# A change to a kernel

A Trainium2 kernel in raw Bass. Each change is traced through the code before it is run; then its result is given, and at the end why.

## The inputs

From the reference program:

~~~python
kernel_name = 'mk_gnn_preln_d4_gnn_r16_8eb32e'
~~~

The reference program's inputs, by name, type and shape:

~~~text
x: float32 [3125, 256]
src: int32 [103125]
dst: int32 [103125]
edge_type_64: int32 [103125]
edge_type_8: int32 [103125]
node_type_4: int32 [3125]
L0_gnn_k_linears: float32 [4, 256, 256]
L0_gnn_q_linears: float32 [4, 256, 256]
L0_gnn_v_linears: float32 [4, 256, 256]
L0_gnn_a_linears: float32 [4, 256, 256]
L0_gnn_relation_att: float32 [8, 4, 64, 64]
L0_gnn_relation_msg: float32 [8, 4, 64, 64]
L0_gnn_relation_pri: float32 [8, 4]
L0_gnn_skip: float32 [4]
L1_gnn_weight: float32 [256, 256]
L1_gnn_attn_l: float32 [4, 64]
L1_gnn_attn_r: float32 [4, 64]
L2_gnn_W_gc: float32 [256, 256]
L2_gnn_b_gc: float32 [256]
L2_gnn_W_res: float32 [256, 256]
L2_gnn_b_res: float32 [256]
L2_gnn_Wg: float32 [256, 64]
L2_gnn_bg: float32 [64]
L2_gnn_w1: float32 [64, 256, 512]
L2_gnn_b1: float32 [64, 512]
L2_gnn_w2: float32 [64, 512, 256]
L2_gnn_b2: float32 [64, 256]
L2_gnn_gamma: float32 [256]
L2_gnn_beta: float32 [256]
L3_gnn_query_emb: float32 [256]
L3_gnn_Wq: float32 [256, 256]
L3_gnn_bq: float32 [256]
L3_gnn_Wk: float32 [256, 256]
L3_gnn_bk: float32 [256]
L3_gnn_Wv: float32 [256, 256]
L3_gnn_bv: float32 [256]
L3_gnn_rel_w: float32 [64, 64]
L3_gnn_Wo: float32 [256, 256]
L3_gnn_bo: float32 [256]
L3_gnn_gamma: float32 [256]
L3_gnn_beta: float32 [256]
~~~

## The kernel

This version passes the check below. Parts that the changes do not touch are left out, as marked.

~~~python
import concourse.bass as bass
from concourse import mybir
from contextlib import ExitStack, contextmanager
F32, BF16, I32, U32 = mybir.dt.float32, mybir.dt.bfloat16, mybir.dt.int32, mybir.dt.uint32
ALU, ACT, AX = mybir.AluOpType, mybir.ActivationFunctionType, mybir.AxisListType
P = 128
N, E, D = 3125, 103125, 256
H, DK = 4, 64
NT, R8, R64 = 4, 8, 64
NB = -(-N // P)
NBP = NB + 1
NP = NBP * P
# ... lines 13 to 26 left out
EX, HID, CAP = 64, 512, 1024
NTILE = N * 2 // P + EX
SLOTS = NTILE * P
# ... lines 30 to 55 left out
def rows(t, start, count=P):
    return t[bass.ds(start, count), :]
def at_least(eng, sem, count):
    if not isinstance(count, int) or count > 0:
# ... lines 60 to 64 left out
def run_ahead(eng, times, body):
    body(0, True)
    with eng.Fori(1, times - 1) as i:
        body(snap(eng, i + 0), True)
    body(times - 1, False)
def snap(eng, v):
    return v if isinstance(v, int) else eng.snap(v)
# ... lines 72 to 91 left out
def layer0_nodes(nc, A, T, K):
    with Stage(nc, "l0n") as S:
# ... lines 94 to 159 left out
        w_in, ra_in, rk_ps, rk_done = S.sem("w_in"), S.sem("ra_in"), S.sem("rk_ps"), S.sem("rk_done")
# ... lines 161 to 178 left out
        def _(sp):
# ... lines 180 to 198 left out
            for w, a in ((wq, "q"), (wk, "k"), (wv, "v")):
                sp.dma_start(w[:, :, :, :].rearrange("p t c n -> p (t c) n"),
                             A[f"L0_gnn_{a}_linears"].rearrange("t (c p) n -> p (t c) n", p=P)).then_inc(w_in, 16)
# ... lines 202 to 205 left out
            def load(i):
                for u in range(2):
                    at_least(sp, x_used[u], i)
                    r = snap(sp, (2 * i + u) * P)
                    sp.dma_start(x[:, u, :], rows(T["x0"], r)).then_inc(x_in[u], 16)
                    sp.dma_start(mk[:, u, :], rows(T["tmask"], r)).then_inc(x_in[u], 16)
            def step(i, more):
                n = snap(sp, i + 1)
                if more:
                    load(n)
                for u in range(2):
                    r = snap(sp, (2 * i + u) * P)
# ... lines 218 to 220 left out
                    sp.dma_start(rows(T["q0"], r), q3[:, u, :, :].rearrange("p j n -> p (j n)")).then_inc(tab_out[u], 16)
                    sp.dma_start(rows(T["table0"].rearrange("(n r) c -> n (r c)", r=R8), r),
# ... lines 223 to 227 left out
            sp.dma_start(T["xslot"][0:SLOTS, :].rearrange("(b p) n -> p b n", p=P), zero[:, :].unsqueeze(1).to_broadcast([P, NTILE, D])).then_inc(stored, 16)
# ... lines 229 to 232 left out
            with sp.Fori(2, STEPS - 1) as i:
                step(snap(sp, i + 0), True)
# ... lines 235 to 240 left out
        def _(pool):
# ... lines 242 to 267 left out
            for i in range(NI):
                e0 = pool.value_load(K["items"][0:1, 0, i:i + 1], min_val=0, max_val=E)
                pool.dma_start(K["recs"][:, i, :, :].rearrange("p g c -> p (g c)"),
                               T["rec"][bass.ds(e0, EW), :].rearrange("(p g) c -> p (g c)", g=G)).then_inc(recs_in, 16)
            pool.wait_ge(recs_in, 16 * (NI + 1))
        @block.vector
        def _(dve):
# ... lines 275 to 376 left out
            def onehots(k):
                at_least(dve, oh_used, k)
                c0 = snap(dve, k * (HS * HG))
                for c in range(HS):
                    for out, w, v in ((ohl, P, lof), (ohh, NBP, hif)):
                        last = dve.tensor_tensor(out[c].rearrange("p (g k) -> p g k", g=HG), K["iota"][0:EC, 0:w].unsqueeze(1).to_broadcast([EC, HG, w]),
                                                 v[:, bass.ds(c0 + c * HG, HG)].unsqueeze(2).to_broadcast([EC, HG, w]), ALU.is_equal)
                last.then_inc(oh_built, 1)
            def masked(i):
                for u in range(2):
                    dve.wait_ge(x_in[u], snap(dve, (i + 1) * 32))
                    normalise(nc, dve, x[:, u, :], st[:, u, :], mv[:, u, :], h[:, u, :], var_ready[u], root_ready[u], snap(dve, i + 1))
# ... lines 389 to 393 left out
            def step(i, more):
                n = snap(dve, i + 1)
                if more:
                    masked(n)
                for u in range(2):
                    at_least(dve, tab_out[u], snap(dve, i * 32))
# ... lines 400 to 414 left out
            with dve.Fori(FIRST, STEPS - 1) as i:
                step(snap(dve, i + 0), True)
                onehots(snap(dve, i - (FIRST - 1)))
# ... lines 418 to 423 left out
        def _(pe):
# ... lines 425 to 430 left out
            pe.wait_ge(w_in, 48)
            pe.wait_ge(rk_done, 2)
            def turn_rows(i):
                for u in range(2):
                    pe.wait_ge(hm_ready[u], snap(pe, i + 1))
                    at_least(pe, hT_ready, snap(pe, 2 * i + u))
# ... lines 437 to 439 left out
            def step(i, more):
                n = snap(pe, i + 1)
                pe.wait_ge(hT_ready, snap(pe, 2 * i + 2))
# ... lines 443 to 454 left out
                for u in range(2):
                    for c in range(8):
                        k, j, hh = c // 4, c // 2 % 2, c % 2
                        at_least(pe, big_out, snap(pe, i * 16 + (u * 8 + c - 1)))
# ... lines 459 to 472 left out
            def degrees(k):
                pe.wait_ge(oh_built, snap(pe, k + 1))
# ... lines 475 to 486 left out
            with pe.Fori(FIRST, STEPS - 1) as i:
                step(snap(pe, i + 0), True)
                degrees(snap(pe, i - FIRST))
# ... lines 490 to 493 left out
        def _(act):
            def roots(i):
                for u in range(2):
                    root(nc, act, mv[:, u, :], K["eps"], var_ready[u], root_ready[u], snap(act, i + 1))
            def turned(i):
                for u in range(2):
                    act.wait_ge(t_ps[u], snap(act, i + 1))
                    act.activation(hT[:, :, u, :], pT[:, :, :], ACT.Copy).then_inc(hT_ready, 1)
            def step(i, more):
                n = snap(act, i + 1)
# ... lines 504 to 512 left out
                for u in range(2):
                    at_least(act, tab_out[u], snap(act, i * 32))
                    for c in range(8):
                        k, hd = c // 4, c % 4
                        act.wait_ge(big_ps, snap(act, i * 16 + (u * 8 + c + 1)))
                        act.activation(tab[:, u, :, k, hd * DK:(hd + 1) * DK], pB[c % 2][:, :, :], ACT.Copy).then_inc(big_out, 1)
                    act.wait_ge(big_out, snap(act, i * 16 + (u * 8 + 8)))
# ... lines 520 to 528 left out
def attention_items(nc, name, table, ridx, q, agg, T, K, rel=None):
    with Stage(nc, name) as S:
# ... lines 531 to 588 left out
        def live(m):
            return 0 <= m < NBT
        @block.sync
        def _(sp):
# ... lines 593 to 610 left out
            def load_queries(n):
                b0 = sp.value_load(K["items"][0:1, 1, n:n + 1], min_val=0, max_val=NB * P)
                if n >= QS:
                    sp.wait_ge(qe_ps, n - QS + 1)
                sp.dma_start(qb[:, n % QS, :, :].rearrange("p j n -> p (j n)"), q[bass.ds(b0, P), :]).then_inc(q_in[n % QS], 16)
            def store(n):
                b0 = sp.value_load(K["items"][0:1, 1, n:n + 1], min_val=0, max_val=NB * P)
                ends = sp.value_load(K["items"][0:1, 5, n:n + 1], min_val=0, max_val=1)
                sp.wait_ge(item_done, n + 1)
                sp.dma_start(agg[bass.ds(b0, P), :], acc[:, n % BI, :, :].rearrange("p h c -> p (h c)"), cond=ends).then_inc(stored[n % BI], 16)
            load_rows(0)
            load_queries(0)
            if first:
                for h in range(H):
                    sp.dma_start(K["pen"][bass.ds(h, BI * G, H), :, 1:P + 1], T["drow"].rearrange("(m k) p -> k m p", k=BI * G)).then_inc(pen_in, 16)
# ... lines 626 to 636 left out
        def _(pool):
# ... lines 638 to 647 left out
            for n in range(NI):
# ... lines 649 to 651 left out
                for g in range(G):
                    pool.indirect_dma_start(kv[:, n % SK, g, :], None, table[:, :],
                                            bass.IndirectOffsetOnAxis(ap=K["recs"][:, n, g, ridx:ridx + 1], axis=0)).then_inc(kv_ready[n % SK], 16)
        @block.vector
        def _(dve):
# ... lines 657 to 755 left out
            for t in range(-BI, NI + BI):
# ... lines 757 to 765 left out
                if live(m) and j == 1:
# ... lines 767 to 770 left out
                if live(m) and j == 1:
# ... lines 772 to 775 left out
                if live(m) and j == 0:
                    run_max(m)
                if live(m) and j == 1:
# ... lines 779 to 781 left out
                if live(m) and j == 0:
                    run_ends(m)
                if live(m) and j == 1:
# ... lines 785 to 795 left out
        def _(pe):
# ... lines 797 to 864 left out
            for t in range(-BI, NI + BI):
                m, j = divmod(t, BI)
                n = t + BI
                if live(m) and j == 0:
                    turn_scores(m)
                if live(m) and j == 1:
# ... lines 871 to 873 left out
                if live(m) and j == 0:
# ... lines 875 to 879 left out
        def _(act):
# ... lines 881 to 917 left out
            for t in range(0, NI + 1):
                m, j = divmod(t, BI)
                y = t - 1
                if live(m) and j == 1:
# ... lines 922 to 925 left out
                if live(m) and j == 0:
# ... lines 927 to 929 left out
def layer12_nodes(nc, A, T, K, M):
    WX = D + 2 * H
    with Stage(nc, "l12n") as S:
# ... lines 933 to 978 left out
        def _(sp):
# ... lines 980 to 985 left out
            for t in range(NBP):
                sp.wait_ge(tb_ready, t + 1)
                sp.dma_start(rows(T["table1"], t * P), tb[:, t % TB, :]).then_inc(tb_out[t % TB], 16)
                sp.dma_start(rows(T["tablel"], t * P), tb[:, t % TB, D:D + H]).then_inc(tb_out[t % TB], 16)
# ... lines 990 to 998 left out
        def _(pool):
# ... lines 1000 to 1002 left out
            for t in range(NBP):
                j = t // GW
                pool.indirect_dma_start(gd[:, t, :], None, T["table1"][:, :], bass.IndirectOffsetOnAxis(ap=di[:, t:t + 1], axis=0)).then_inc(g_in[j], 16)
                pool.indirect_dma_start(gs[:, t, :], None, T["tablel"][:, :], bass.IndirectOffsetOnAxis(ap=si[:, t:t + 1], axis=0)).then_inc(g_in[j], 16)
# ... lines 1007 to 1203 left out
def sum_items(nc, name, table, A, T, K, M):
    with Stage(nc, name) as S:
# ... lines 1206 to 1220 left out
        def _(pool):
# ... lines 1222 to 1225 left out
            for i in range(NI):
# ... lines 1227 to 1229 left out
                for g in range(G):
                    pool.indirect_dma_start(row[:, s, g, 0:D], None, table[:, :],
                                            bass.IndirectOffsetOnAxis(ap=idx[:, i, g:g + 1], axis=0)).then_inc(row_ready[s], 16)
# ... lines 1233 to 1274 left out
        def _(act):
            for i in range(NI):
                s, n = turn(i)
                b = act.value_load(K["items"][0:1, 2, i:i + 1], min_val=0, max_val=NB)
# ... lines 1279 to 1281 left out
                last = act.activation(all_agg[:, bass.ds(b, 1), :].rearrange("p b c -> p (b c)"), acc[:, s, :], ACT.Copy)
                last.then_inc(filed[s], 1)
        @block.sync
        def _(sp):
# ... lines 1286 to 1290 left out
            sp.dma_start(M["bg"][:, :], A["L2_gnn_bg"].rearrange("(o n) -> o n", o=1).to_broadcast([P, EX])).then_inc(next_in, 16)
            sp.wait_ge(next_in, 16 * 6)
def route(nc, A, T, K, M):
    with Stage(nc, "gate") as S:
# ... lines 1295 to 1299 left out
        lg = S.sb("lg", [P, NBP, EX])
        v8 = S.sb("v8", [P, NBP, 8])
        i8 = S.sb("i8", [P, NBP, 8], U32)
        live = S.sb("live", [P, NBP])
# ... lines 1304 to 1307 left out
        oh = S.sb("oh", [P, 2, EX, NBP], BF16)
        picked = S.sb("picked", [P, EX, NBP])
        again = S.sb("again", [P, EX, NBP])
        upto = S.sb("upto", [P, EX, NBP], BF16)
        before = S.sb("before", [P, P], BF16)
        ones = S.sb("ones", [P, P], BF16)
        ps = S.sb("ps", [P, EX, NBP])
        pr = S.sb("pr", [P, 2, EX, NBP])
# ... lines 1316 to 1322 left out
        to = S.sb("to", [P, NBP, 2], I32)
        cc = S.sb("cc", [EX, 1])
        s8 = S.sb("s8", [EX, CAP // P])
        nt = S.sb("nt", [EX, 1])
        ts = S.sb("ts", [EX, 2])
        dg = S.sb("dg", [EX, EX])
        ji = S.sb("ji", [EX, NTILE], I32)
        jf = S.sb("jf", [EX, NTILE])
        s8i = S.sb("s8i", [EX, CAP // P], I32)
        sr = S.sb("sr", [P, EX])
        tf = S.sb("tf", [1, 2, NTILE])
        EB = EX // 4
# ... lines 1335 to 1347 left out
        def _(pool):
# ... lines 1349 to 1351 left out
            pool.iota(ji[:, :], pattern=[[1, NTILE]], base=0, channel_multiplier=0)
# ... lines 1353 to 1358 left out
            for t in range(NBP):
                for k in range(2):
                    pool.indirect_dma_start(T["xslot"][:, :], bass.IndirectOffsetOnAxis(ap=to[:, t, k:k + 1], axis=0), xx[:, t, :], None).then_inc(sent, 16)
            pool.wait_ge(sent, 16 * 2 * NBP)
        @block.vector
        def _(dve):
            dve.tensor_scalar(rd[:, :], agg[:, :, D], 1.0, None, ALU.max).then_inc(clipped, 1)
            dve.tensor_tensor(bias[:, 0, :], bias[:, 0, :], bias[:, 1, :], ALU.add)
            dve.tensor_reduce(live[:, :], K["mask"][:, :, 0, :], AX.X, ALU.add)
# ... lines 1368 to 1378 left out
            def logits(t):
                dve.wait_ge(l_ps, t + 1)
                dve.tensor_tensor(lg[:, t, :], pL[t % 2][:, 0:EX], bg[:, :], ALU.add).then_inc(lg_ready, 1)
# ... lines 1382 to 1399 left out
            alive = live[:, :].unsqueeze(2).to_broadcast([P, NBP, 2])
# ... lines 1401 to 1404 left out
            for k in range(2):
                last = dve.tensor_tensor(oh[:, k, :, :], K["iota"][:, 0:EX].unsqueeze(2).to_broadcast([P, EX, NBP]),
                                         ef[:, :, k].unsqueeze(1).to_broadcast([P, EX, NBP]), ALU.is_equal)
# ... lines 1408 to 1418 left out
            dve.tensor_scalar(cc[:, :], pCount[0:EX, 0:1], float(CAP), None, ALU.min)
# ... lines 1420 to 1423 left out
            dve.tensor_copy(ts[:, 0:1], pFirst[0:EX, 0:1])
            dve.drain()
            dve.tensor_tensor(ts[:, 1:2], ts[:, 0:1], nt[:, :], ALU.add)
            dve.tensor_scalar(dg[:, :], K["ident"][0:EX, 0:EX], ts[:, 0:1], float(FAR), ALU.mult, ALU.mult)
# ... lines 1428 to 1431 left out
            dve.tensor_copy(sr[:, :], pBase[:, 0:EX])
            dve.tensor_scalar(tf[:, 0, :], pTiles[0:1, 0:NTILE], float(EX - 1), None, ALU.min)
            dve.tensor_scalar(tf[:, 1, :], pTiles[0:1, 0:NTILE], float(EX), None, ALU.is_lt)
            dve.drain()
            dve.tensor_copy(K["tiles"][:, :, :], tf[:, :, :])
# ... lines 1437 to 1442 left out
            dve.tensor_tensor(pr[:, :, :, :], oh[:, :, :, :], ps[:, :, :].unsqueeze(1).to_broadcast([P, 2, EX, NBP]), ALU.mult)
# ... lines 1444 to 1476 left out
        @block.scalar
        def _(act):
            act.wait_ge(clipped, 1)
            act.activation(rd[:, :], rd[:, :], ACT.Sqrt).then_inc(rooted, 1)
            def turned(t):
                act.wait_ge(t_ps, t + 1)
                if t >= 2:
                    act.wait_ge(xx_ps, t - 1)
                act.activation(mT[:, t % 2, :, :].rearrange("p c k -> p (c k)"), pT[t % 2][:, :], ACT.Copy).then_inc(mT_ready, 1)
            def turned_xx(t):
                act.wait_ge(t2_ps, t + 1)
                if t >= 2:
                    act.wait_ge(l_ps, t - 1)
                act.activation(xT[:, t % 2, :, :].rearrange("p c k -> p (c k)"), pT2[t % 2][:, 0:2 * P], ACT.Copy).then_inc(xT_ready, 1)
            for t in range(NBP + 2):
                if t < NBP:
                    turned(t)
                if 0 <= t - 2 < NBP:
                    turned_xx(t - 2)
            act.wait_ge(dv_ready, 1)
            act.activation(ev[:, :], dv[:, :], ACT.Exp).then_inc(ev_ready, 1)
        @block.tensor
        def _(pe):
            def turn(t):
                pe.wait_ge(mh_ready, t + 1)
                if t >= 2:
                    pe.wait_ge(mT_ready, t - 1)
                for c in range(4):
                    x = mh[:, t % 2, c * P:(c + 1) * P] if c < 2 else h2[:, t, (c - 2) * P:(c - 1) * P]
                    last = pe.transpose(pT[t % 2][:, c * P:(c + 1) * P], x, K["ident"][:, :])
                last.then_inc(t_ps, 1)
            def residual(t):
                pe.wait_ge(mT_ready, t + 1)
                if t >= 2:
                    pe.wait_ge(xx_ready, t - 1)
                for c in range(4):
                    last = pe.matmul(pXX[t % 2][:, 0:D], mT[:, t % 2, c, :], w[:, c, :], start=(c == 0), stop=(c == 3))
                last.then_inc(xx_ps, 1)
            def turn_xx(t):
                pe.wait_ge(xx_ready, t + 1)
                if t >= 2:
                    pe.wait_ge(xT_ready, t - 1)
                for c in range(2):
                    last = pe.transpose(pT2[t % 2][:, c * P:(c + 1) * P], xx[:, t, c * P:(c + 1) * P], K["ident"][:, :])
                last.then_inc(t2_ps, 1)
            def logits(t):
                pe.wait_ge(xT_ready, t + 1)
                if t >= 2:
                    pe.wait_ge(lg_ready, t - 1)
                for c in range(2):
                    last = pe.matmul(pL[t % 2][:, 0:EX], xT[:, t % 2, c, :], wg[:, c, :], start=(c == 0), stop=(c == 1))
                last.then_inc(l_ps, 1)
            for t in range(NBP + 3):
                if t < NBP:
                    turn(t)
                if 0 <= t - 1 < NBP:
                    residual(t - 1)
                if 0 <= t - 2 < NBP:
                    turn_xx(t - 2)
                if 0 <= t - 3 < NBP:
                    logits(t - 3)
            pe.wait_ge(bf_ready, 1)
            pe.wait_ge(consts, 1)
            pe.wait_ge(upto_ready, 1)
            pe.matmul(pCount[0:EX, 0:1], upto[:, :, NBP - 1], ones[:, 0:1], start=True, stop=True).then_inc(count_ps, 1)
            flat = lambda a: a.rearrange("p e t -> p (e t)")
            pe.wait_ge(lg_ready, NBP)
            for b in range(4):
                out = wide[:, b, 0:EB * NBP]
                e = slice(b * EB, (b + 1) * EB)
                pe.matmul(out, before[:, :], flat(oh[:, 0, e, :]), start=True, stop=False)
                pe.matmul(out, before[:, :], flat(oh[:, 1, e, :]), start=False, stop=False)
                last = pe.matmul(out, ones[:, :], flat(upto[:, e, :]), start=False, stop=True)
            last.then_inc(rank_ps, 1)
            pe.wait_ge(nt_ready, 1)
            pe.matmul(pFirst[0:EX, 0:1], K["upper"][0:EX, 0:EX], nt[:, :], start=True, stop=True).then_inc(first_ps, 1)
            pe.wait_ge(dg_ready, 1)
            pe.matmul(pBase[:, 0:EX], K["ones"][0:EX, :], dg[:, :], start=True, stop=True)
            pe.matmul(pTiles[0:1, 0:NTILE], K["ones"][0:EX, 0:1], jf[:, :], start=True, stop=True).then_inc(base_ps, 1)
def experts(nc, A, T, K):
# ... lines 1557 to 1562 stand in the diff
        b2 = S.sb("b2", [P, U, D])
        x = S.sb("x", [P, U, D])
        xT = S.sb("xT", [P, U, 2, P])
        b1T = S.sb("b1T", [P, U, HC])
        h1 = S.sb("h1", [P, U, HC, P])
        y = S.sb("y", [P, U, D])
        zero = S.sb("zero", [P, D])
        pX = [S.ps(f"pX{u}", [P, 4, P]) for u in range(2)]
        pH = [S.ps(f"pH{u}", [P, HC, P]) for u in range(2)]
        pY = [S.ps(f"pY{u}", [P, 512]) for u in range(2)]
        w_in, stored = S.sems_of("w_in", U), S.sems_of("stored", U)
        x_ps, xT_ready, h_ps, h_ready, y_ps, y_ready = (S.sem(k) for k in ("x_ps", "xT_ready", "h_ps", "h_ready", "y_ps", "y_ready"))
        turn, zeroed, dump = S.sem("turn"), S.sem("zeroed"), S.sem("dump")
        block = S.block()
        def need(eng, sem, i, u):
            at_least(eng, sem, snap(eng, i * U + (u + 1)))
        @block.sync
        def _(sp):
# ... lines 1581 to 1600 stand in the diff
                    if not (isinstance(i, int) and i == NTILE // U - 1):
                        load(i + 1, u)
            step(0)
            with sp.Fori(1, NTILE // U - 1) as i:
                step(i)
            step(NTILE // U - 1)
            sp.wait_ge(dump, 16)
            for u in range(U):
                sp.wait_ge(stored[u], 16 * (NTILE // U))
        @block.gpsimd
        def _(pool):
            pool.memset(zero[:, :], 0.0).then_inc(zeroed, 1)
        @block.tensor
        def _(pe):
            def turn_rows(i, u):
                pe.wait_ge(w_in[u], snap(pe, (i + 1) * 80))
                need(pe, xT_ready, *((i, u - 2) if u >= 2 else (i - 1, u + U - 2)))
                for c in range(2):
                    pe.transpose(pX[u % 2][:, c, :], x[:, u, bass.ds(c, P, 2)], K["ident"][:, :])
                pe.transpose(pX[u % 2][:, 2, 0:HC], b1[:, u, :], K["ident"][0:HC, 0:HC]).then_inc(x_ps, 1)
            def hidden(i, u):
                need(pe, xT_ready, i, u)
                need(pe, h_ready, *((i, u - 2) if u >= 2 else (i - 1, u + U - 2)))
                for m in range(HC):
                    for c in range(2):
                        last = pe.matmul(pH[u % 2][:, m, :], w1[:, u, c, m * P:(m + 1) * P], xT[:, u, c, :], start=(c == 0), stop=(c == 1))
                last.then_inc(h_ps, 1)
            def result(i, u):
                need(pe, h_ready, i, u)
                need(pe, y_ready, *((i, u - 2) if u >= 2 else (i - 1, u + U - 2)))
                for m in range(HC):
                    last = pe.matmul(pY[u % 2][:, 0:D], h1[:, u, m, :], w2[:, u, m, :], start=(m == 0), stop=(m == HC - 1))
                last.then_inc(y_ps, 1)
            def step(i):
                turn_rows(i, 0)
                for u in range(U):
                    if u + 1 < U:
                        turn_rows(i, u + 1)
                    hidden(i, u)
                    if u > 0:
                        result(i, u - 1)
                result(i, U - 1)
            repeat(pe, NTILE // U, step)
        @block.scalar
        def _(act):
            def step(i):
                for u in range(U):
                    need(act, h_ps, i, u)
                    need(act, xT_ready, i, u)
                    need(act, y_ps, i - 1, u)
                    for m in range(HC):
                        last = act.activation(h1[:, u, m, :], pH[u % 2][:, m, :], ACT.Gelu, bias=b1T[:, u, m:m + 1])
                    last.then_inc(h_ready, 1)
            repeat(act, NTILE // U, step)
        @block.vector
        def _(dve):
            def turned(i, u):
                need(dve, x_ps, i, u)
                need(dve, h_ready, i - 1, u)
                dve.tensor_copy(b1T[:, u, :], pX[u % 2][:, 2, 0:HC])
                dve.tensor_copy(xT[:, u, :, :], pX[u % 2][:, 0:2, :]).then_inc(xT_ready, 1)
            def result(i, u):
                at_least(dve, stored[u], snap(dve, i * 16))
                need(dve, y_ps, i, u)
                dve.tensor_tensor(y[:, u, :], pY[u % 2][:, 0:D], b2[:, u, :], ALU.add).then_inc(y_ready, 1)
            def step(i):
                turned(i, 0)
                for u in range(U):
                    if u + 1 < U:
                        turned(i, u + 1)
                    if u > 0:
                        result(i, u - 1)
                result(i, U - 1)
            repeat(dve, NTILE // U, step)
def combine(nc, A, T, K, M):
    with Stage(nc, "comb") as S:
        U = 4
        QB = (7, 7, 6, 6)
        Q0 = (0, 7, 14, 20)
        xx = M["xx"]
# ... lines 1681 to 1712 left out
        def _(pool):
            for t in range(NBP):
                if t >= U:
                    pool.wait_ge(y_done, t - U + 1)
                for k in range(2):
                    pool.indirect_dma_start(ya[:, t % U, k, :], None, T["yslot"][:, :], bass.IndirectOffsetOnAxis(ap=K["slot"][:, t, k:k + 1], axis=0)).then_inc(y_in[t % U], 16)
# ... lines 1719 to 1786 left out
def layer3_nodes(nc, A, T, K, M):
    with Stage(nc, "l3n") as S:
# ... lines 1789 to 1820 left out
        def _(sp):
# ... lines 1822 to 1824 left out
            for t in range(NBP):
                sp.wait_ge(kv_ready, t + 1)
                sp.dma_start(rows(T["table3"], t * P), kv[:, t % R, :, :].rearrange("p k n -> p (k n)")).then_inc(kv_out[t % R], 16)
                sp.wait_ge(q_split, t + 1)
                sp.dma_start(rows(T["q3"], t * P), q3[:, t % R, :, :].rearrange("p j n -> p (j n)")).then_inc(q_out[t % R], 16)
# ... lines 1830 to 1963 left out
def output(nc, A, T, K, out):
    with Stage(nc, "fin") as S:
# ... lines 1966 to 1983 left out
        w_in, gb_in = S.sem("w_in"), S.sem("gb_in")
# ... lines 1985 to 2069 left out
        def _(pe):
# ... lines 2071 to 2087 left out
            pe.wait_ge(w_in, 32)
# ... lines 2089 to 2095 left out
        def _(act):
            act.dma_start(w[:, :, :], A["L3_gnn_Wo"].rearrange("(c p) n -> p c n", p=P)).then_inc(w_in, 16)
            act.dma_start(bo[:, :], A["L3_gnn_bo"].rearrange("(o n) -> o n", o=1)).then_inc(w_in, 16)
# ... lines 2099 to 2111 left out
SCRATCH = {"x0": ([NP, D], F32), "rec": ([EP, 4], I32), "tmask": ([NP, 2 * NT], F32), "itemf": ([NI, 4], F32),
# ... lines 2113 to 2115 left out
           "xslot": ([SLOTS + 2 * NBP * P, D], F32), "yslot": ([SLOTS + P, D], F32), "x3": ([NP, D], F32), "h3": ([NP, D], F32),
           "q3": ([NP, 3 * D], BF16), "table3": ([NP, 2 * D], F32), "rel": ([R64, 3 * DK], BF16), "drow": ([NI * G, P], BF16), "erow": ([NI * G, P], BF16), "agg3": ([NP, H * HV], F32)}
DEBUG = False
def build(nc, A, out):
    ctx = ExitStack()
    with ctx:
        T = {k: nc.dram_tensor(f"t_{k}", s, d, **({"kind": "ExternalOutput"} if DEBUG else {})).ap() for k, (s, d) in SCRATCH.items()}
        sb = lambda name, shape, dt=F32: ctx.enter_context(nc.sbuf_tensor(f"k_{name}", shape, dt))
        K = {"ident": sb("ident", [P, P]), "ones": sb("ones", [P, P]), "upper": sb("upper", [P, P]), "iota": sb("iota", [P, P]),
# ... lines 2125 to 2130 left out
             "slot": sb("slot", [P, NBP, 2], I32), "share": sb("share", [P, NBP, 2]), "tiles": sb("tiles", [1, 2, NTILE], I32)}
# ... lines 2132 to 2134 left out
        with ExitStack() as held:
            on = lambda name, shape: held.enter_context(nc.sbuf_tensor(f"moe_{name}", shape, F32))
            M = {"xx": on("xx", [P, NBP, D])}
            with ExitStack() as front:
                on = lambda name, shape: front.enter_context(nc.sbuf_tensor(f"moe_{name}", shape, F32))
                M |= {"agg": on("agg", [P, NBP, D + 1]), "h2": on("h2", [P, NBP, D]), "w": on("w", [P, 4, D]),
                      "wg": on("wg", [P, 2, EX]), "bias": on("bias", [P, 2, D]), "bg": on("bg", [P, EX])}
# ... lines 2142 to 2166 left out
~~~

## The check

Each version is built for the chip and then run in the instruction-level simulator with its race detector on. The run must end, and the outputs must be finite and agree with the reference within bounds. A version can fail by a data race, a semaphore race, a deadlock, NaN or inf, wrong values, a read of memory that it has not written, or a refusal by the build. The simulator fills memory that was never written with NaN and refuses most reads of bytes that still belong to an earlier tile. The race detector takes semaphore waits and drains, with what follows from them, as order. Queue order serves between TensorE's matmuls and transposes, except in the row-tile case below; on another engine it does not order a compute instruction's write after an earlier compute instruction's read, whatever the distance. It also counts as data races, when nothing orders them, two engines on one PSUM bank and 32-partition quadrant, reads included; two matmuls from different row tiles of one tiling mode into one bank and quadrant; and two Pool instructions in which different Q7 cores both read or both write the same 16 partitions, the cores being counted from each operand's start partition. A wait on an engine's compute instruction covers its earlier compute instructions. Most reads of SBUF or PSUM bytes last written under another tensor's name are refused, padding included.

## Change 1, to the kernel above

~~~diff
--- before.py
+++ after.py
@@ -1557,6 +1557,7 @@
     with Stage(nc, "exp") as S:
         HC = HID // P
         U = 8
+        TURNS = NTILE // U
         w1 = S.sb("w1", [P, U, 2, HID])
         w2 = S.sb("w2", [P, U, HC, D])
         b1 = S.sb("b1", [HC, U, P])
@@ -1581,20 +1582,20 @@
             sp.wait_ge(zeroed, 1)
             sp.dma_start(T["yslot"][SLOTS:SLOTS + P, :], zero[:, :]).then_inc(dump, 16)
             def load(i, u):
-                e = sp.value_load(K["tiles"][0:1, 0, bass.ds(i * U + u, 1)], min_val=0, max_val=EX - 1)
-                live = sp.value_load(K["tiles"][0:1, 1, bass.ds(i * U + u, 1)], min_val=0, max_val=1)
+                e = sp.value_load(K["tiles"][0:1, 0, bass.ds(i + u * TURNS, 1)], min_val=0, max_val=EX - 1)
+                live = sp.value_load(K["tiles"][0:1, 1, bass.ds(i + u * TURNS, 1)], min_val=0, max_val=1)
                 need(sp, y_ready, i - 1, u)
                 sp.sem_inc(turn, 1)
                 sp.dma_start(w1[:, u, :, :], A["L2_gnn_w1"][bass.ds(e, 1), :, :].rearrange("e (p c) n -> p (e c) n", c=2), cond=live).then_inc(w_in[u], 16)
                 sp.dma_start(w2[:, u, :, :], A["L2_gnn_w2"][bass.ds(e, 1), :, :].rearrange("e (c p) n -> p (e c) n", p=P), cond=live).then_inc(w_in[u], 16)
-                sp.dma_start(x[:, u, :], rows(T["xslot"], snap(sp, (i * U + u) * P)), cond=live).then_inc(w_in[u], 16)
+                sp.dma_start(x[:, u, :], rows(T["xslot"], snap(sp, (i + u * TURNS) * P)), cond=live).then_inc(w_in[u], 16)
                 sp.dma_start(b1[:, u, :], A["L2_gnn_b1"][bass.ds(e, 1), :].rearrange("e (m p) -> (e m) p", p=P)).then_inc(w_in[u], 16)
                 sp.dma_start(b2[:, u, :], A["L2_gnn_b2"][bass.ds(e, 1), :].to_broadcast([P, D]), cond=live).then_inc(w_in[u], 16)
             for u in range(U):
                 load(0, u)
             def step(i):
                 for u in range(U):
-                    r = snap(sp, (i * U + u) * P)
+                    r = snap(sp, (i + u * TURNS) * P)
                     need(sp, y_ready, i, u)
                     sp.sem_inc(turn, 1)
                     sp.dma_start(rows(T["yslot"], r), y[:, u, :]).then_inc(stored[u], 16)
~~~

### Trace

1. The diff, in order.
   - Hunk 1 adds `TURNS = NTILE // U`. No buffer is touched.
   - Hunk 2 changes the tile number of slot `u` in turn `i` from `i * U + u` to `i + u * TURNS`. This applies to both `value_load` reads of `K["tiles"]`, the `xslot` row start and the `yslot` row start. Buffers `w1, w2, x, b1, b2, y`, semaphores `w_in[u]`, `stored[u]`, `turn`, and the counts in `need` keep their form.

2. Sizes. `NTILE = 3125 * 2 // 128 + 64` = 48 + 64 = 112, so `TURNS` = 14 with no remainder.
   - Slot 0 covers tiles 0..13, slot 1 covers 14..27, slot 5 covers 70..83, slot 6 covers 84..97 and slot 7 covers 98..111.
   - Turn 0 takes 0, 14, 28, 42, 56, 70, 84, 98. Turn 7 takes 7, 21, ..., 105. Turn 13 takes 13, 27, ..., 111.
   - Each tile appears once. The largest row start is 111 * 128 = 14208, and its 128 rows end at SLOTS = 14336. Bounds and coverage close.

3. Do load and store agree? `load` reads `xslot` at `(i + u * TURNS) * P`, and `step` writes `yslot` at the same expression. Expert `e` comes from the same index. `load(i + 1, u)` gives `i + 1 + u * 14`, at most 111 because of the guard on the last turn. The mapping is consistent.

4. Could semaphore counts shift? Each load still issues five DMAs on `w_in[u]`, and PE waits `(i + 1) * 80`. Turn 0 needs 80 and turn 13 needs 1120. The passing code already has false `cond` DMAs for dead tiles and still finishes, so a skipped DMA must still give its increment. The next load waits on `y_ready` for (i - 1, u), and stores wait on (i, u). The counts close.

5. What does `cond=live` leave in the slot? `live` comes from `tf[:, 1, :] = pTiles < EX`. `pTiles` sums `jf` over experts for each tile, and `ts` holds each expert's first tile and its end. This reads as the number of experts ended by tile j, though the line that makes `jf` is left out. The cap `min EX - 1` on the expert row fits that: live tiles form a prefix and the tail is dead.
   - Before the change, turn 0 used tiles 0..7. At least 6 experts' worth of tiles is certain there, because 6250 assignments fill many. Every slot was therefore filled once, and later dead tiles reused old bytes harmlessly.

6. Is tile 98 live now? Live tiles number the sum of ceil(count / 128) over 64 experts, with counts totalling at most 6250.
   - That sum is below 48.8 + 64, and 112 is only the worst case.
   - With an average of 97.7 rows per expert, rounding adds about half a tile for each used expert, giving about 64 to 85.
   - Even counts under 128 give exactly 64. Reaching 99 would need at least 35 extra tiles above one per expert.
   - Slot 7 in turn 0, and in every later turn, therefore most likely has `live` = 0. Slot 6 (tile 84) is probably dead too.

7. Who else writes `x[:, 7, :]`, `w1[:, 7]`, `w2[:, 7]`, `b2[:, 7]`? The printed stage has only the conditional DMAs. Pool's `memset` covers `zero` alone. `b1` is loaded without `cond`, so it is written. No write under these names reaches slot 7.

8. Who reads them? PE runs `turn_rows(0, 7)` unconditionally after `w_in[7]` reaches 80: `pe.transpose(pX[1][:, c, :], x[:, 7, bass.ds(c, P, 2)], ...)`. Then `hidden(0, 7)` reads `w1` and `result(0, 7)` reads `w2`. DVE reads `b2[:, 7]`. These bytes are unwritten, or still carry an earlier stage's tensor, since each `Stage` allocates its own names. Most such reads are refused. If slot 6 is dead, `turn_rows(0, 6)` meets it earlier.

9. Could the result be harmless, as dead `yslot` rows are not gathered by used slots? The final values might be, but the read itself comes first and is checked.

10. Operand legality: the `bass.ds` starts are still a register plus a constant, simpler than before, on SBUF partition 0 and DRAM rows. No engine rule changes.

11. Weighing: order, counts, bounds and mapping hold. The fault is data-dependent through the live tile count, but for any ordinary routing it occurs on every schedule. The forecast is a read of never-written slot memory in the first turn, ahead of any NaN in an output.

Verdict before the run: it reads memory that it has not written, or goes out of bounds (chance of passing: 4 in 100).

### Result

The version read memory that it had not written, or went out of bounds.

~~~text
RuntimeError: Attempt to read data for sbuf tensor exp_w1 (id: 173) accessed memory that's potentially conflicting with
  - moe_h2 (line 2140, 
~~~

## Trying a fix

Step 8 found this: slot memory never filled in turn 0. The cut message names `exp_w1`, read in `hidden`, over bytes of `moe_h2`, allocated at line 2140. The repair here fills `w1`, `w2`, `x` and `b2` of every slot once, so `load(0, u)` drops the condition.

~~~diff
--- before.py
+++ after.py
@@ -1584,12 +1584,13 @@
             def load(i, u):
                 e = sp.value_load(K["tiles"][0:1, 0, bass.ds(i + u * TURNS, 1)], min_val=0, max_val=EX - 1)
-                live = sp.value_load(K["tiles"][0:1, 1, bass.ds(i + u * TURNS, 1)], min_val=0, max_val=1)
+                first = isinstance(i, int) and i == 0
+                live = {} if first else {"cond": sp.value_load(K["tiles"][0:1, 1, bass.ds(i + u * TURNS, 1)], min_val=0, max_val=1)}
                 need(sp, y_ready, i - 1, u)
                 sp.sem_inc(turn, 1)
-                sp.dma_start(w1[:, u, :, :], A["L2_gnn_w1"][bass.ds(e, 1), :, :].rearrange("e (p c) n -> p (e c) n", c=2), cond=live).then_inc(w_in[u], 16)
-                sp.dma_start(w2[:, u, :, :], A["L2_gnn_w2"][bass.ds(e, 1), :, :].rearrange("e (c p) n -> p (e c) n", p=P), cond=live).then_inc(w_in[u], 16)
-                sp.dma_start(x[:, u, :], rows(T["xslot"], snap(sp, (i + u * TURNS) * P)), cond=live).then_inc(w_in[u], 16)
+                sp.dma_start(w1[:, u, :, :], A["L2_gnn_w1"][bass.ds(e, 1), :, :].rearrange("e (p c) n -> p (e c) n", c=2), **live).then_inc(w_in[u], 16)
+                sp.dma_start(w2[:, u, :, :], A["L2_gnn_w2"][bass.ds(e, 1), :, :].rearrange("e (c p) n -> p (e c) n", p=P), **live).then_inc(w_in[u], 16)
+                sp.dma_start(x[:, u, :], rows(T["xslot"], snap(sp, (i + u * TURNS) * P)), **live).then_inc(w_in[u], 16)
                 sp.dma_start(b1[:, u, :], A["L2_gnn_b1"][bass.ds(e, 1), :].rearrange("e (m p) -> (e m) p", p=P)).then_inc(w_in[u], 16)
-                sp.dma_start(b2[:, u, :], A["L2_gnn_b2"][bass.ds(e, 1), :].to_broadcast([P, D]), cond=live).then_inc(w_in[u], 16)
+                sp.dma_start(b2[:, u, :], A["L2_gnn_b2"][bass.ds(e, 1), :].to_broadcast([P, D]), **live).then_inc(w_in[u], 16)
             for u in range(U):
                 load(0, u)
~~~

Turn 0 now writes every slot before `w_in[u]` reaches 80, so later dead tiles reuse bytes of their own tensors. A dead tile's expert row is clamped to `EX - 1`, and layer 0 zeroes all SLOTS rows of `xslot`, so the added reads stay in written memory. Five increments of 16 per load remain. The risk left is a build detail of the copy without `cond`, or a value fault hidden so far; `b1` already loads in that form. Chance of passing: 88 in 100.

The patched version passed the check.

The run confirms that loading all eight slots unconditionally in turn 0 gets through the check; the patched version was not run on a chip. It cures the fault, since those bytes are now really written, and adds no wait. It gives up skipping four DMAs for each dead tile of turn 0, and keeps the new tile mapping whole. That `w2`, `x` and `b2` need the same treatment was not tested alone; the message names only `exp_w1`.

## Why change 1 failed

The rule comes from the check: most reads of SBUF or PSUM bytes last written under another tensor's name are refused. Before the change, turn 0 took tiles 0 to 7, which are live, so each slot was filled before a later skip reused it. Whether a chip would give wrong outputs is unclear: `y` of a dead tile goes to `yslot` rows that live slots likely do not gather, but the lines that fix the slots are left out.

The trace in hindsight. Steps 5 to 8 decided it. The failing run settles that some first-turn slot was dead; which one first is not printed, and step 6's range of 64 to 85 live tiles allows slot 5 (tile 70), 6 or 7. Step 5 says "at least 6 experts' worth of tiles is certain there", which is a wrong measure: what matters is the least number of live tiles. `cc` caps each expert at `CAP` = 1024 rows, which is 8 tiles. Even if all 3125 nodes chose the same two experts, those two would fill 16 tiles, so tiles 0 to 7 are live, provided that the left-out lines count and order the tiles as step 5 reads them. Step 5 also inferred the meaning of `jf` from a left-out line, and step 6 estimated the live count. Its sum leaves out the cap of `cc`, which can only lower that count. Step 8 expected the transpose of `x` to meet the fault first, but that read was not the one refused. It also put stale bytes down to an earlier stage's tensor, while `moe_h2` is allocated in `build`, not in a `Stage`. The patched version passed with turn 0 filled, which bears out the cause.

To carry over. When a change remaps which tile a buffer slot takes on its first turn, check that the slot is still certain to be written before its first read, by a conditional load that must run there or by an unconditional write, since the reads of that turn and of later turns whose loads are skipped rely on those bytes.
